# Layer-norm preamble rebalanced: squaring and part of the H scaling moved to GpSimd, with sign and pack work interleaved per quad

A Trainium2 kernel in raw Bass, reviewed for correctness before it was run.

## The reference

~~~python
import numpy as np
import jax
import jax.numpy as jnp
def _softmax(x, axis=-1):
    return jax.nn.softmax(x, axis=axis)
def _gelu(x):
    return jax.nn.gelu(x, approximate=True)
def _silu(x):
    return jax.nn.silu(x)
def _sigmoid(x):
    return jax.nn.sigmoid(x)
def _layernorm(x, axis=-1, eps=1e-05):
    m = jnp.mean(x, axis=axis, keepdims=True)
    v = jnp.var(x, axis=axis, keepdims=True)
    return (x - m) / jnp.sqrt(v + eps)
def _scatter_add(tgt, idx, src, axis=0):
    return tgt.at[idx].add(src)
def _segment_sum(src, seg, n):
    return jax.ops.segment_sum(src, seg, n)
kernel_name = 'mk_adj_preln_d1_adj_r2_3fd27f'
def setup_inputs(seed: int=0):
    np.random.seed(seed)
    _w = jnp.asarray
    def _rec_inputs():
        import jax
        import jax.numpy as jnp
        _gk = jax.random.key(seed)
        x = -9.29e-06 + 0.01 * jax.random.normal(jax.random.fold_in(_gk, 1), (8192, 128), jnp.float32)
        _a = jax.random.bernoulli(jax.random.fold_in(_gk, 2), 0.000976562, (8192, 8192))
        _af = _a.astype(jnp.float32)
        adj = _af
        return (x, adj)
    x, adj = _rec_inputs()
    def _L0_gnn_setup():
        import jax, jax.numpy as jnp
        import numpy as np
        N = 2048
        IN_C = 128
        OUT_C = 128
        H = 4
        D = OUT_C // H
        C_CURV = 1.0
        EPS = 1e-15
        MAX_TANH_ARG = 1.0 - 1e-05
        NEG_INF = -1e+30
        def logmap0(x, c):
            sqrt_c = jnp.sqrt(c)
            xn = jnp.maximum(jnp.linalg.norm(x, axis=-1, keepdims=True), EPS)
            arg = jnp.minimum(sqrt_c * xn, MAX_TANH_ARG)
            return jnp.arctanh(arg) * x / (sqrt_c * xn)
        def expmap0(v, c):
            sqrt_c = jnp.sqrt(c)
            vn = jnp.maximum(jnp.linalg.norm(v, axis=-1, keepdims=True), EPS)
            return jnp.tanh(sqrt_c * vn) * v / (sqrt_c * vn)
        key = jax.random.key(seed)
        k_x, k_adj, k_w, k_al, k_ar = jax.random.split(key, 5)
        x = 0.01 * jax.random.normal(k_x, (N, IN_C), dtype=jnp.float32)
        adj = (jax.random.uniform(k_adj, (N, N)) < 0.004).astype(jnp.float32)
        lim_w = float(np.sqrt(6.0 / (IN_C + OUT_C)))
        W = jax.random.uniform(k_w, (OUT_C, IN_C), minval=-lim_w, maxval=lim_w, dtype=jnp.float32)
        lim_a = float(np.sqrt(6.0 / (H + D)))
        a_l = jax.random.uniform(k_al, (H, D), minval=-lim_a, maxval=lim_a, dtype=jnp.float32)
        a_r = jax.random.uniform(k_ar, (H, D), minval=-lim_a, maxval=lim_a, dtype=jnp.float32)
        bias = jnp.zeros((OUT_C,), dtype=jnp.float32)
        return {'x': x, 'adj': adj, 'W': W, 'a_l': a_l, 'a_r': a_r, 'bias': bias}
    _L0_gnn_all = _L0_gnn_setup()
    _L0_gnn_in = {k: v for k, v in _L0_gnn_all.items() if k in ('W', 'a_l', 'a_r', 'bias')}
    del _L0_gnn_all
    return {'x': x, 'adj': adj, 'L0_gnn_W': _L0_gnn_in['W'], 'L0_gnn_a_l': _L0_gnn_in['a_l'], 'L0_gnn_a_r': _L0_gnn_in['a_r'], 'L0_gnn_bias': _L0_gnn_in['bias']}
def reference(x, adj, L0_gnn_W, L0_gnn_a_l, L0_gnn_a_r, L0_gnn_bias):
    import jax
    import jax.numpy as jnp
    def _L0_gnn_ref(x, adj, W, a_l, a_r, bias):
        import jax, jax.numpy as jnp
        import numpy as np
        N = 2048
        IN_C = 128
        OUT_C = 128
        H = 4
        D = OUT_C // H
        C_CURV = 1.0
        EPS = 1e-15
        MAX_TANH_ARG = 1.0 - 1e-05
        NEG_INF = -1e+30
        def logmap0(x, c):
            sqrt_c = jnp.sqrt(c)
            xn = jnp.maximum(jnp.linalg.norm(x, axis=-1, keepdims=True), EPS)
            arg = jnp.minimum(sqrt_c * xn, MAX_TANH_ARG)
            return jnp.arctanh(arg) * x / (sqrt_c * xn)
        def expmap0(v, c):
            sqrt_c = jnp.sqrt(c)
            vn = jnp.maximum(jnp.linalg.norm(v, axis=-1, keepdims=True), EPS)
            return jnp.tanh(sqrt_c * vn) * v / (sqrt_c * vn)
        n = x.shape[0]
        x_tan = logmap0(x, C_CURV)
        h = (x_tan @ W.T).reshape(n, H, D)
        e_l = jnp.einsum('nhd,hd->nh', h, a_l)
        e_r = jnp.einsum('nhd,hd->nh', h, a_r)
        logits = e_l[:, None, :] + e_r[None, :, :]
        logits = jax.nn.leaky_relu(logits, negative_slope=0.2)
        adj_hat = adj + jnp.eye(n, dtype=adj.dtype)
        mask = (adj_hat > 0)[:, :, None]
        logits = jnp.where(mask, logits, NEG_INF)
        attn = jax.nn.softmax(logits, axis=1)
        out = jnp.einsum('ijh,jhd->ihd', attn, h).reshape(n, -1)
        out = out + bias
        out = jax.nn.silu(out)
        return expmap0(out, C_CURV)
    h = jnp.maximum(_layernorm(x, axis=-1), 0.0)
    x = x + _L0_gnn_ref(h, adj, L0_gnn_W, L0_gnn_a_l, L0_gnn_a_r, L0_gnn_bias)
    return x
_drawn_inputs = setup_inputs
def setup_inputs(seed=0):
    import zlib
    import numpy as np
    out = dict(_drawn_inputs(seed))
    spreads = {'L0_gnn_bias': (0.0, 0.1)}
    factors = {}
    for name, (base, spread) in spreads.items():
        noise = np.random.default_rng([zlib.crc32(name.encode()), seed]).standard_normal(out[name].shape)
        drawn = base * np.exp(spread * noise) if base else spread * noise
        out[name] = jnp.asarray(drawn.astype(out[name].dtype))
    for name, factor in factors.items():
        out[name] = (out[name] * factor).astype(out[name].dtype)
    return out
~~~

## The kernel before

This version passed the check below.

Parts that the change does not touch are left out, as marked.

~~~python
from contextlib import ExitStack
import concourse.bass as bass
from concourse import mybir
P = 128
ALU = mybir.AluOpType
ACT = mybir.ActivationFunctionType
AX = mybir.AxisListType.X
F32 = mybir.dt.float32
BF16 = mybir.dt.bfloat16
I32 = mybir.dt.int32
U32 = mybir.dt.uint32
HEADS = 4
BITS = 8
SEG = 64
SLOTS = 24
NEAR = 12
OCT = 8
ROUNDS = SLOTS // 8
PEEL = 3
CHUNK = 2048
MAX_TANH_ARG = 1.0 - 1e-05
EPS_LN = 1e-05
EPS_NORM = 1e-15
NEG = -1e30
class Steps:
    def __init__(self, eng, sem, base=0, apart=False):
        self.eng, self.sem, self.base, self.n, self.apart = eng, sem, base, 0, apart
    def done(self, ins):
# ... lines 29 to 34 left out
def build(nc, x, adj, W, a_l, a_r, bias, ident_d, packw_d, posrow_d, onesrow_d, selfid_d, headsel_d, colid_d, ltri_d, allones_d, iota_e_d, out):
    N, D = x.shape
    T = N // P
    PAIRS = T // 2
    WORDS = N // BITS
    NCH = N // CHUNK
    BPC = CHUNK // WORDS
    NSEG = WORDS // SEG
    CANDS = NSEG * 8
    HD = D // HEADS
    ROW = D + HEADS
    RW = ROW + HEADS
    PIECE = 16
    NPIECE = T // PIECE
    QUADS = T // 4
    EXPO = 127 * WORDS
    ENTRIES = PEEL * SLOTS
    N_WORDS, N_DEC, N_ATT, N_VL, N_VATT, N_MERGE = 21, 74, 4, 10, 4, 10
    N_POL = 6
    POLISH = (1, 2, 3, 4, 5)
    POLISH_ACT = (1, 2, 3, 4, 6)
    EARLY = (0, 1, 2)
    OVER = SLOTS - NEAR
    AHEAD = 7
    RING = 3
    FREE = 2
    table = nc.dram_tensor("table", (N, ROW), F32, kind="Internal").ap()
    with ExitStack() as ctx:
        def sb(name, shape, dt=F32):
            return ctx.enter_context(nc.sbuf_tensor(name, shape, dt))
        def ps(name, shape, dt=F32):
            return ctx.enter_context(nc.psum_tensor(name, shape, dt))
        def sem(name):
            return ctx.enter_context(nc.semaphore(name))
        ident = sb("ident", [P, P])
        packw = sb("packw", [P, BITS, P], BF16)
        posrow = sb("posrow", [3, WORDS], BF16)
        onesrow = sb("onesrow", [3, P], BF16)
        selfid = sb("selfid", [P, T])
        headsel = sb("headsel", [P, HEADS])
# ... lines 75 to 79 left out
        X = sb("X", [P, T, D])
        H = sb("H", [P, T, RW])
        adjbuf = sb("adjbuf", [P, 2, NCH, CHUNK])
        signs = sb("signs", [P, NCH, CHUNK], BF16)
        GG = sb("GG", [P, RING * NEAR, ROW])
        G = GG[:, :, :].rearrange("p (b k) r -> p b k r", b=RING)
        GV = G[:, OCT % RING, :, :]
# ... lines 87 to 177 left out
        acc, part = kept[:, 2, :], kept[:, 3, :]
        keys = ps("keys", [P, 2, WORDS])
        po = ps("po", [P, 2, 512])
        pt = ps("pt", [P, 2, 512])
        x_landed = [sem(f"x_landed{i}") for i in range(NPIECE)]
        w_landed = sem("w_landed")
        const_landed = sem("const_landed")
        adj_landed = [sem(f"adj_landed{i}") for i in range(2 * NCH)]
        cleared = sem("cleared")
        tiny_set = sem("tiny_set")
        w_turned = sem("w_turned")
        a_spread = sem("a_spread")
        waug_ready = sem("waug_ready")
        means_ready = sem("means_ready")
        centred = sem("centred")
        squared = sem("squared")
        relu_ready = sem("relu_ready")
        sq_read = sem("sq_read")
        turned = sem("turned")
        rT_ready = sem("rT_ready")
        h_done = sem("h_done")
        h_read = sem("h_read")
        prep_step = sem("prep_step")
        stat_ready = sem("stat_ready")
        root_ready = sem("root_ready")
        arg_ready = sem("arg_ready")
        logs_ready = sem("logs_ready")
        scaled = sem("scaled")
        table_stored = sem("table_stored")
        signed = sem("signed")
        packed = sem("packed")
        keys_read = sem("keys_read")
        dec_step = sem("dec_step")
        lists_ready = sem("lists_ready")
        gathered = [sem(f"gathered{b}") for b in range(RING)]
        att_step = sem("att_step")
        dens_made = sem("dens_made")
        logits_ready = sem("logits_ready")
# ... lines 216 to 275 left out
        slow_stored = sem("slow_stored")
        out_ready = sem("out_ready")
        out_stored = sem("out_stored")
        SPAN = PIECE * D
        GGflat = GG[:, :, :].rearrange("p k r -> p (k r)")
        halves = (kept_o[:, :, :, :].rearrange("p a t c -> p (a t c)"), GGflat)
        def centred_piece(b):
            return halves[b][:, 0:SPAN].rearrange("p (t c) -> p t c", c=D)
        squares = GGflat[:, SPAN:2 * SPAN].rearrange("p (t c) -> p t c", c=D)
        x_t = x.rearrange("(t p) c -> p t c", p=P)
        out_t = out.rearrange("(t p) c -> p t c", p=P)
        table_t = table.rearrange("(t p) c -> p t c", p=P)
        def along(ap, n):
            return ap.unsqueeze(2).broadcast_to([ap.shape[0], ap.shape[1], n])
        colid = adjbuf[:, 1, :, :].rearrange("p c n -> p (c n)")
        slow_keys = adjbuf[:, 0, :, :].rearrange("p c n -> p (c n)")
        slow_own = G[:, 1, 0, :]
        slow_x, slow_out = kept[:, 0, :], kept[:, 1, :]
        MAXROUNDS = N // 8
        def any_flagged(eng):
            eng.wait_ge(any_ready, 1)
            eng.nop(nofuse=True)
            return eng.value_load(anyi[0:1, 0:1], min_val=0, max_val=T)
        def control(eng, t):
            eng.wait_ge(ctl_ready, t + 1)
# ... lines 301 to 303 left out
            base = eng.value_load(ctl[0:1, bass.ds(t, 1), 2], min_val=0, max_val=T * MAXROUNDS)
            return flag, rank, base
        def round_count(eng, t, rank):
            eng.wait_ge(rounds_ready, rank + 1)
# ... lines 308 to 316 left out
        def _(sp):
            def load_adj(t, b, c):
                sp.dma_start(adjbuf[:, b, c, :], adj[bass.ds(t * P, P), c * CHUNK:(c + 1) * CHUNK]) \
                    .then_inc(adj_landed[b * NCH + c], 16)
            for i in range(NPIECE):
                sp.dma_start(X[:, i * PIECE:(i + 1) * PIECE, :], x_t[:, i * PIECE:(i + 1) * PIECE, :]) \
# ... lines 323 to 328 left out
            for dst, src in ((packw[:, :, :], packw_d), (posrow[:, :], posrow_d), (onesrow[:, :], onesrow_d),
                             (selfid[:, :], selfid_d), (ltri[:, :], ltri_d), (allones[:, :], allones_d),
                             (iota_e[:, :], iota_e_d),
                             (biasb[:, :], bias.unsqueeze(0).broadcast_to([P, D]))):
                sp.dma_start(dst, src).then_inc(const_landed, 16)
            for t in range(2):
                for c in range(NCH):
                    load_adj(t, t, c)
            with sp.Fori(1, PAIRS) as pair:
                for b in range(2):
                    for c in range(NCH):
                        sp.wait_ge(signed, pair * (2 * NCH) + (b * NCH + c + 1 - 2 * NCH))
                        load_adj(pair * 2 + b, b, c)
            with sp.If(any_flagged(sp) > 0):
# ... lines 343 to 351 left out
                        sp.wait_ge(slow_out_ready, rank + 1)
                        sp.dma_start(out[bass.ds(t * P, P), :], slow_out).then_inc(slow_stored, 16)
                        sp.wait_ge(slow_stored, rank * 16 + 16)
                        sp.nop(nofuse=True)
            sp.wait_ge(out_stored, 16 * (T // OCT))
        @block.gpsimd
        def _(pool):
            nc.gpsimd.memset(GGflat[:, :], 0.0).then_inc(cleared, 1)
            pool.wait_ge(cleared, 1)
            for i in range(NPIECE):
                here = slice(i * PIECE, (i + 1) * PIECE)
                pool.wait_ge(means_ready, i + 1)
                if i >= 2:
                    pool.wait_ge(turned, (i - 1) * (PIECE // 4))
                nc.gpsimd.tensor_tensor(centred_piece(i % 2), X[:, here, :], along(mean[:, here], D), ALU.subtract) \
                    .then_inc(centred, 1)
            for i in range(NPIECE):
                pool.wait_ge(scaled, i + 1)
                pool.dma_start(table_t[:, i * PIECE:(i + 1) * PIECE, :], H[:, i * PIECE:(i + 1) * PIECE, 0:ROW]) \
                    .then_inc(table_stored, 16)
            pool.wait_ge(table_stored, 16 * NPIECE)
            def fetch(buf, index, done):
                for k in range(NEAR):
                    nc.gpsimd.indirect_dma_start(
                        buf[:, k, :], None, table, bass.IndirectOffsetOnAxis(ap=index[:, k:k + 1], axis=0),
                        bounds_check=N - 1, oob_is_err=False).then_inc(done, 16)
            with pool.Fori(0, T // OCT) as g:
                for i in range(OCT):
                    if i % 4 == 0:
                        pool.wait_ge(lists_ready, g * 2 + (i // 4 + 1))
                    if i == RING - 1:
                        pool.wait_ge(vsummed, g + 1)
                    else:
                        pool.wait_ge(summed, g * OCT + (i - RING + (1 if i >= RING else 2) + FREE))
                    pool.nop(nofuse=True)
                    fetch(G[:, i % RING, :, :], idx[:, i // 4, i % 4, :], gathered[i % RING])
                pool.wait_ge(vlists_ready, g + 1)
                pool.wait_ge(summed, g * OCT + (OCT - RING + 1 + FREE))
                pool.nop(nofuse=True)
                fetch(GV, vidx[:, :], gathered[OCT % RING])
            with pool.If(any_flagged(pool) > 0):
                with pool.Fori(0, T) as t:
                    flag, rank, base = control(pool, t)
                    with pool.If(flag > 0):
                        count = round_count(pool, t, rank)
                        for r in round_loop(pool, count):
                            with pool.If(r < count):
                                pool.wait_ge(round_lists, base + r + 1)
                                pool.nop(nofuse=True)
                                for k in range(8):
                                    nc.gpsimd.indirect_dma_start(
                                        G[:, 0, k, :], None, table,
                                        bass.IndirectOffsetOnAxis(ap=idx8[:, k:k + 1], axis=0),
                                        bounds_check=N - 1, oob_is_err=False).then_inc(round_gathered, 16)
        @block.scalar
        def _(act):
            def sign(t, b, first=False, chunks=range(NCH)):
                for c in chunks:
                    act.wait_ge(adj_landed[b * NCH + c], (t - b) * 8 + 16)
                    if not first:
                        act.wait_ge(packed, t * NCH + (c + 1 - NCH))
                    nc.scalar.activation(signs[:, c, :], adjbuf[:, b, c, :], ACT.Sign, bias=neg_tiny[:, :]) \
                        .then_inc(signed, 1)
            def keep(quad):
                act.wait_ge(h_done, quad + 1)
                for j in range(2):
                    last = nc.scalar.copy(H[:, 4 * quad + 2 * j:4 * quad + 2 * j + 2, :],
                                          po[:, j, 0:2 * RW].rearrange("p (t c) -> p t c", c=RW))
                last.then_inc(h_read, 1)
            act.wait_ge(tiny_set, 1)
            for i in range(NPIECE):
                act.wait_ge(centred, i + 1)
                if i:
                    act.wait_ge(sq_read, 2 * i)
                else:
                    act.wait_ge(cleared, 1)
                nc.scalar.activation(squares, centred_piece(i % 2), ACT.Square).then_inc(squared, 1)
                act.wait_ge(relu_ready, i + 1)
                act.wait_ge(sq_read, 2 * i + 1)
                nc.scalar.activation(squares, centred_piece(i % 2), ACT.Square).then_inc(squared, 1)
                for j in range(PIECE // 4):
                    quad = i * (PIECE // 4) + j
                    act.wait_ge(turned, quad + 1)
                    if quad >= 2:
                        act.wait_ge(h_done, quad - 1)
                    nc.scalar.copy(rT[:, quad % 2, :], pt[:, quad % 2, :]).then_inc(rT_ready, 1)
                    if quad:
                        keep(quad - 1)
                if i in EARLY:
                    sign(EARLY.index(i), EARLY.index(i) % 2, i == EARLY[0])
            keep(QUADS - 1)
            act.wait_ge(stat_ready, 1)
            nc.scalar.activation(root[:, :, :], stat[:, :, :], ACT.Sqrt).then_inc(root_ready, 1)
            act.wait_ge(arg_ready, 1)
            nc.scalar.activation(sm[:, 2, :], sm[:, 1, :], ACT.Ln, bias=1.0, scale=1.0).then_inc(logs_ready, 1)
            nc.scalar.activation(sm[:, 3, :], sm[:, 1, :], ACT.Ln, bias=1.0, scale=-1.0).then_inc(logs_ready, 1)
            def keep_sums(g, j):
                if j == 0:
                    act.wait_ge(merged, g + 1)
                act.wait_ge(summed, g * OCT + (j + 1 + FREE))
                nc.scalar.copy(kept[:, j, :], po[:, j % 2, 0:D]).then_inc(sums_kept, 1)
            def polish(g, part):
                if part == 0:
                    act.wait_ge(o_ready, g)
                    nc.scalar.activation(eo[:, :, :], o[:, :, :], ACT.Exp, scale=-1.0).then_inc(silu_step, 1)
                    act.wait_ge(silu_step, g * 2 - 1)
                    nc.scalar.activation(eo[:, :, :], eo[:, :, :], ACT.Ln, bias=1.0).then_inc(silu_step, 1)
                    act.wait_ge(silu_step, g * 2)
                    nc.scalar.activation(eo[:, :, :], eo[:, :, :], ACT.Exp, scale=-1.0).then_inc(expo_ready, 1)
                elif part == 1:
                    act.wait_ge(silu_ready, g)
                    nc.scalar.activation(eo[:, :, :], o[:, :, :], ACT.Square).then_inc(o_squared, 1)
                elif part == 2:
                    act.wait_ge(norms_ready, g)
                    nc.scalar.activation(root8[:, :], nrm[:, :], ACT.Sqrt).then_inc(norms_rooted, 1)
                elif part == 3:
                    act.wait_ge(norms_kept, g)
                    nc.scalar.activation(tanh8[:, :], norm8[:, :], ACT.Tanh).then_inc(tanh_ready, 1)
# ... lines 470 to 476 left out
            def octet(g, first, last):
                for j in range(OCT):
# ... lines 479 to 481 left out
                    if j > 1:
                        keep_sums(g, j - 1)
                    ahead = (t + AHEAD + 1, (j + AHEAD + 1) % 2, False)
                    if not last:
                        sign(*ahead, range(NCH // 2))
                    if j == 0 and not first:
                        scales(g - 1)
                    if not last:
                        sign(*ahead, range(NCH // 2, NCH))
                    if j == 1:
                        keep_sums(g, 0)
                    if not first and j in POLISH_ACT:
                        polish(g, POLISH_ACT.index(j))
                    if j == 4:
                        for h in range(2):
                            act.wait_ge(place_turned, g * 2 + (h + 1))
                            nc.scalar.copy(placeT[:, 4 * h:4 * h + 4, :].rearrange("p t e -> p (t e)"),
                                           pt[:, 0, :]).then_inc(placeT_ready, 1)
                keep_sums(g, OCT - 1)
                act.wait_ge(vlogits_ready, g + 1)
                nc.scalar.activation(vprob[:, :, :], vlg[:, :, :], ACT.Exp).then_inc(vprobs_ready, 1)
            act.nop(nofuse=True).then_inc(sums_kept, FREE)
            for t in range(len(EARLY), AHEAD + 1):
                sign(t, t % 2)
            octet(0, True, False)
            with act.Fori(1, T // OCT - 1) as g:
                octet(g, False, False)
            octet(T // OCT - 1, False, True)
            scales(T // OCT - 1)
            for n in range(len(POLISH)):
                polish(T // OCT, n)
            with act.If(any_flagged(act) > 0):
                with act.Fori(0, T) as t:
                    flag, rank, base = control(act, t)
                    with act.If(flag > 0):
# ... lines 517 to 521 left out
                        act.wait_ge(slow_o, rank + 1)
                        nc.scalar.activation(eo[:, 0, :], o[:, 0, :], ACT.Exp, scale=-1.0).then_inc(slow_expo, 1)
                        act.wait_ge(slow_nrm, rank + 1)
                        nc.scalar.activation(root8[:, 0:1], nrm[:, 0:1], ACT.Sqrt).then_inc(slow_root, 1)
# ... lines 526 to 528 left out
        def _(pe):
            pe.wait_ge(w_landed, 16 * 5)
            nc.tensor.transpose(pt[:, 0, 0:P], wraw[:, :], ident[:, :]).then_inc(w_turned, 1)
            pe.wait_ge(a_spread, 1)
            nc.tensor.matmul(pt[:, 1, 0:2 * HEADS], wraw[:, :], ablk[:, :], start=True, stop=True) \
                .then_inc(w_turned, 1)
            pe.wait_ge(waug_ready, 1)
            def turn(quad, b, first):
                pe.wait_ge(relu_ready, quad // (PIECE // 4) + 1)
                if not first:
                    pe.wait_ge(rT_ready, quad - 1)
                for j in range(4):
                    tt = (quad % (PIECE // 4)) * 4 + j
                    last = nc.tensor.transpose(pt[:, b, j * P:(j + 1) * P],
                                               centred_piece(quad // (PIECE // 4) % 2)[:, tt, :], ident[:, :])
                last.then_inc(turned, 1)
            def project(quad, b):
                pe.wait_ge(rT_ready, quad + 1)
                if quad:
                    pe.wait_ge(h_read, quad)
                for j in range(4):
                    last = nc.tensor.matmul(po[:, j // 2, (j % 2) * RW:(j % 2 + 1) * RW],
                                            rT[:, b, j * P:(j + 1) * P], waug[:, :], start=True, stop=True)
                last.then_inc(h_done, 1)
            def pack(t, b):
                if not isinstance(t, int) or t >= 2:
                    pe.wait_ge(keys_read, t - 1)
                for half in range(WORDS // 512):
                    nc.tensor.matmul(keys[:, b, half * 512:(half + 1) * 512], onesrow[:, :],
                                     posrow[:, half * 512:(half + 1) * 512], start=True, stop=False)
                for c in range(NCH):
                    pe.wait_ge(signed, t * NCH + (c + 1))
                    for k in range(BPC):
                        for half in range(WORDS // 512):
                            at = k * WORDS + half * 512
                            last = nc.tensor.matmul(keys[:, b, half * 512:(half + 1) * 512],
                                                    packw[:, c * BPC + k, :], signs[:, c, at:at + 512],
                                                    start=False, stop=(c * BPC + k == BITS - 1))
                    last.then_inc(packed, 1)
            turn(0, 0, True)
            for quad in range(QUADS):
                if quad + 1 < QUADS:
                    turn(quad + 1, (quad + 1) % 2, quad + 1 < 2)
                project(quad, quad % 2)
                if (quad + 1) % (PIECE // 4) == 0 and quad // (PIECE // 4) in EARLY:
                    if quad // (PIECE // 4) == EARLY[0]:
                        pe.wait_ge(const_landed, 16 * 8)
                    pack(EARLY.index(quad // (PIECE // 4)), EARLY.index(quad // (PIECE // 4)) % 2)
            pe.wait_ge(h_read, QUADS)
            def sums(t, b, r):
                pe.wait_ge(sums_kept, t + (FREE - 1))
                pe.wait_ge(weighted, t + 1)
                for k in range(NEAR):
                    nc.tensor.matmul(po[:, b, 0:D], ident[:, :], G[:, r, k, 0:D], start=(k == 0), stop=False)
                nc.tensor.matmul(po[:, b, 0:D], ident[:, :], selfp[:, b, :], start=False, stop=True) \
                    .then_inc(summed, 1)
            def ranks(g):
                pe.wait_ge(merged, g + 1)
                pe.wait_ge(more_made, g * 2 + 2)
                nc.tensor.matmul(pt[:, 1, 0:OCT], ltri[:, :], more[:, :], start=True, stop=False)
                for j in range(OCT - 1):
                    nc.tensor.matmul(pt[:, 1, j + 1:OCT], allones[:, :],
                                     more[:, j:j + 1].broadcast_to([P, OCT - 1 - j]), start=False, stop=False)
                nc.tensor.matmul(pt[:, 1, 0:OCT], allones[:, :], zeros[:, :], start=False, stop=True) \
                    .then_inc(ranked, 1)
            def overflow_lists(g):
                pe.wait_ge(placed, g + 1)
                for j in range(OCT):
                    last = nc.tensor.matmul(pt[:, 1, 16:16 + OVER + HEADS], place[:, j, :], far[:, j, :],
                                            start=(j == 0), stop=(j == OCT - 1))
                last.then_inc(far_moved, 1)
# ... lines 600 to 612 left out
            def send_back(g):
                pe.wait_ge(vres_ready, g + 1)
                pe.wait_ge(sums_kept, g * OCT + (OCT + FREE))
                for j in range(OCT):
                    nc.tensor.matmul(po[:, 1, j * 2 * HEADS:(j + 1) * 2 * HEADS], placeT[:, j, :],
                                     vres[:, D:D + 2 * HEADS], start=True, stop=True)
                for j in range(OCT):
                    last = nc.tensor.matmul(pt[:, j // 4, (j % 4) * D:(j % 4 + 1) * D], placeT[:, j, :], vres[:, 0:D],
                                            start=True, stop=True)
                last.then_inc(sent_back, 1)
            def octet(g, first, last):
                for j in range(OCT):
                    if j == 0 and not first:
                        send_back(g - 1)
                    if j == 1 and not first:
                        pe.wait_ge(back_kept, g)
                    sums(g * OCT + j, j % 2, j % RING)
                    if not last:
                        pack(g * OCT + (j + AHEAD + 1), (j + AHEAD + 1) % 2)
                    if j == 3:
                        ranks(g)
                    if j == 4:
                        overflow_lists(g)
                overflow_sums(g)
            for t in range(len(EARLY), AHEAD + 1):
                pack(t, t % 2)
            pe.nop(nofuse=True).then_inc(summed, FREE)
            pe.nop(nofuse=True).then_inc(vsummed, 1)
            octet(0, True, False)
            with pe.Fori(1, T // OCT - 1) as g:
                octet(g, False, False)
            octet(T // OCT - 1, False, True)
            send_back(T // OCT - 1)
            pe.wait_ge(main_done, 1)
            nc.tensor.matmul(po[0:1, 0, 0:T], ones[:, :], rowflag[:, :], start=True, stop=True) \
                .then_inc(flags_counted, 1)
            with pe.If(any_flagged(pe) > 0):
                with pe.Fori(0, T) as t:
                    flag, rank, _ = control(pe, t)
                    with pe.If(flag > 0):
                        pe.wait_ge(degrees_ready, rank + 1)
                        nc.tensor.matmul(po[0:1, 1, 0:P], degree[:, :], ident[:, :], start=True, stop=True) \
                            .then_inc(degrees_turned, 1)
        @block.vector
        def _(dve):
            V = nc.vector
# ... lines 659 to 666 left out
            V.tensor_copy(waug[:, 0:D], pt[:, 0, 0:P])
            V.tensor_copy(waug[:, D:RW], pt[:, 1, 0:2 * HEADS]).then_inc(waug_ready, 1)
            dve.wait_ge(cleared, 1)
            def topk(steps, dst, src, spare, imm):
                for phase in range(2 * ROUNDS - 1):
# ... lines 672 to 684 left out
                    if phase % 2:
                        src = spare
            def extract(t, i, b):
                dve.wait_ge(packed, t * NCH + NCH)
                dve.nop(nofuse=True)
                for s in range(NSEG):
                    last = V.max(cand[:, i, 8 * s:8 * s + 8], keys[:, b, s * SEG:(s + 1) * SEG])
                last.then_inc(keys_read, 1)
            def decode_words(quad):
                dec = Steps(dve, dec_step, quad * N_DEC)
                dve.wait_ge(keys_read, quad * 4 + 4)
                dec.done(V.tensor_reduce(over4[:, :, 0:1], cand[:, :, 7:CANDS:8], AX, ALU.max))
                topk(dec, words, cand, cand2, -1.0)
                assert dec.n == N_WORDS, dec.n
            def decode_lists(quad, q, at):
# ... lines 700 to 733 left out
                V.tensor_scalar(idx[:, q, :, :], idxf[:, :, :], -1.0, None, ALU.add).then_inc(lists_ready, 1)
                e_l = H[:, bass.ds(quad * 4, 4), ROW:RW]
                dec.done(V.tensor_copy(maskel[:, q, :, :, :], e_l.unsqueeze(2).broadcast_to([P, 4, NEAR, HEADS])))
                dec.done(V.tensor_reduce(over[:, bass.ds(quad * 4, 4)], over4[:, :, :], AX, ALU.max))
                dec.done(V.tensor_copy(far[:, at:at + 4, 0:OVER], topc[:, :, NEAR:SLOTS]))
                dec.done(V.tensor_copy(far[:, at:at + 4, OVER:OVER + HEADS], e_l))
# ... lines 740 to 742 left out
                flatel = maskel[:, q, :, :, :].rearrange("p t k h -> p (t k) h")
                step(V.tensor_tensor(flatel, flatel, along(pen[:, :, :].rearrange("p t k -> p (t k)"), HEADS),
                                     ALU.add))
                assert dec.n == N_DEC, dec.n
            def means(i):
                here = slice(i * PIECE, (i + 1) * PIECE)
                dve.wait_ge(x_landed[i], 16)
                st.done(V.tensor_reduce(mean[:, here], X[:, here, :], AX, ALU.add))
                st.wait()
                V.tensor_scalar(mean[:, here], mean[:, here], 1.0 / D, None, ALU.mult).then_inc(means_ready, 1)
            def stats(i):
                here = slice(i * PIECE, (i + 1) * PIECE)
                piece = centred_piece(i % 2)
                dve.wait_ge(squared, 2 * i + 1)
                V.tensor_reduce(stat[:, 0, here], squares, AX, ALU.add).then_inc(sq_read, 1)
                V.tensor_scalar(piece, piece, 0.0, None, ALU.max).then_inc(relu_ready, 1)
                if i + 2 < NPIECE:
                    means(i + 2)
                dve.wait_ge(squared, 2 * i + 2)
                V.tensor_reduce(stat[:, 1, here], squares, AX, ALU.add).then_inc(sq_read, 1)
            means(0)
            means(1)
            stats(0)
            stats(1)
            dve.nop(nofuse=True).then_inc(merged, 1)
            dve.wait_ge(const_landed, 16 * 8)
            extract(0, 0, 0)
            stats(2)
            extract(1, 1, 1)
            stats(3)
            def small(ins):
                st.done(ins)
                st.wait()
            dve.wait_ge(sq_read, 2 * NPIECE)
            V.tensor_scalar(stat[:, 0, :], stat[:, 0, :], 1.0 / D, EPS_LN, ALU.mult, ALU.add).then_inc(stat_ready, 1)
            dve.wait_ge(root_ready, 1)
            extract(2, 2, 0)
            rstd, arg, lp, lm, n, a2, poly, tmp = root[:, 0, :], sm[:, 1, :], sm[:, 2, :], sm[:, 3, :], sm[:, 0, :], sm[:, 4, :], sm[:, 5, :], sm[:, 6, :]
            small(V.reciprocal(rstd, rstd))
            small(V.tensor_tensor(n, root[:, 1, :], rstd, ALU.mult))
            small(V.tensor_scalar(n, n, EPS_NORM, None, ALU.max))
            V.tensor_scalar(arg, n, MAX_TANH_ARG, None, ALU.min).then_inc(arg_ready, 1)
            dve.wait_ge(arg_ready, 1)
            small(V.tensor_tensor(a2, arg, arg, ALU.mult))
            small(V.tensor_scalar(poly, a2, 1.0 / 9, 1.0 / 7, ALU.mult, ALU.add))
            for c in (1.0 / 5, 1.0 / 3, 1.0):
                small(V.tensor_tensor(poly, poly, a2, ALU.mult))
                small(V.tensor_scalar(poly, poly, c, None, ALU.add))
            small(V.tensor_tensor(poly, poly, arg, ALU.mult))
            dve.wait_ge(logs_ready, 2)
            small(V.tensor_tensor(lp, lp, lm, ALU.subtract))
            small(V.tensor_scalar(lp, lp, 0.5, None, ALU.mult))
            small(V.tensor_tensor(poly, poly, lp, ALU.subtract))
            small(V.tensor_scalar(tmp, arg, 0.1, None, ALU.is_lt))
            small(V.tensor_tensor(poly, poly, tmp, ALU.mult))
            small(V.tensor_tensor(lp, lp, poly, ALU.add))
            small(V.reciprocal(n, n))
            small(V.tensor_tensor(lp, lp, n, ALU.mult))
            small(V.tensor_tensor(lp, lp, rstd, ALU.mult))
            dve.wait_ge(h_read, QUADS)
            for i in range(NPIECE):
                here = slice(i * PIECE, (i + 1) * PIECE)
                V.tensor_tensor(H[:, here, :], H[:, here, :], along(lp[:, here], RW), ALU.mult).then_inc(scaled, 1)
            extract(3, 3, 1)
            dve.wait_ge(scaled, NPIECE)
            small(V.tensor_tensor(selfl[:, :, :], H[:, :, D:ROW], H[:, :, ROW:RW], ALU.add))
            small(V.scalar_tensor_tensor(selfl[:, :, :], selfl[:, :, :], 0.2, selfl[:, :, :], ALU.mult, ALU.max))
            decode_words(0)
            decode_lists(0, 0, 0)
            for t in range(4, AHEAD):
                extract(t, t % 4, t % 2)
            def weigh_logits(g, j, at):
                t, b = g * OCT + j, j % 2
                att = Steps(dve, att_step, t * N_ATT)
                def step(ins):
                    att.done(ins)
                    att.wait()
                L = lg[:, b, :, :]
# ... lines 821 to 824 left out
                step(V.scalar_tensor_tensor(near, near, 0.2, near, ALU.mult, ALU.max))
                step(V.tensor_reduce(rowmax[:, at, :], L.rearrange("p k h -> p h k"), AX, ALU.max))
                V.tensor_tensor(L, L, rowmax[:, at:at + 1, :].broadcast_to([P, NEAR + 1, HEADS]),
                                ALU.subtract).then_inc(logits_ready, 1)
                assert att.n == N_ATT
            def weigh_rows(g, j, at):
# ... lines 831 to 837 left out
                V.tensor_tensor(selfp[:, b, :].rearrange("p (h d) -> p h d", h=HEADS),
                                H[:, bass.ds(t, 1), 0:D].rearrange("p u (h d) -> p (u h) d", h=HEADS),
                                along(pr[:, NEAR, :], HD), ALU.mult).then_inc(weighted, 1)
                V.tensor_reduce(den[:, at, :], pr.rearrange("p k h -> p h k"), AX, ALU.add).then_inc(dens_made, 1)
            def overflow_lists(g):
                vl = Steps(dve, vl_step, g * N_VL)
# ... lines 844 to 893 left out
            def overflow_done(g):
                dve.wait_ge(vatt_step, g * N_VATT + N_VATT)
                dve.wait_ge(vsummed, g + 2)
                V.tensor_copy(vres[:, 0:D], pt[:, 0, 0:D]).then_inc(vres_ready, 1)
            def flat(ap):
                return ap.rearrange("p t h -> p (t h)")
            m1, m2 = m12[:, 0, :, :], m12[:, 1, :, :]
            c1, c2 = c12[:, 0, :, :], c12[:, 1, :, :]
            N_MAXIMA = 2
# ... lines 903 to 938 left out
            def polish(g, part):
# ... lines 940 to 953 left out
                elif part == 2:
                    dve.wait_ge(o_squared, g)
                    V.tensor_reduce(nrm[:, :], eo[:, :, :], AX, ALU.add).then_inc(norms_ready, 1)
                elif part == 3:
                    dve.wait_ge(norms_rooted, g)
# ... lines 959 to 1017 left out
            def slow_tile(t, rank, base):
                SLOW, ROUND = 12, 19
# ... lines 1020 to 1043 left out
                for r in round_loop(dve, count):
                    with dve.If(r < count):
# ... lines 1046 to 1059 left out
                        L = lg8[:, 0:8, :]
# ... lines 1061 to 1098 left out
                tstep(V.tensor_tensor(eo[:, 1, :], z, z, ALU.mult))
                V.tensor_reduce(nrm[:, 0:1], eo[:, 1, :], AX, ALU.add).then_inc(slow_nrm, 1)
                dve.wait_ge(slow_root, rank + 1)
                V.tensor_scalar(norm8[:, 0:1], root8[:, 0:1], EPS_NORM, None, ALU.max).then_inc(slow_norm, 1)
# ... lines 1103 to 1128 left out
def kernel(x, adj, L0_gnn_W, L0_gnn_a_l, L0_gnn_a_r, L0_gnn_bias):
# ... lines 1130 to 1133 left out
    N = 8192
    W = N // BITS
# ... lines 1136 to 1153 left out
    for name, a in arrays.items():
        a = np.ascontiguousarray(a)
        feed[f"in_{name}"] = a
        args.append(nc.dram_tensor(f"in_{name}", a.shape, mybir.dt.from_np(a.dtype), kind="ExternalInput").ap())
    args.append(nc.dram_tensor("out", (N, P), F32, kind="ExternalOutput").ap())
# ... lines 1159 to 1162 left out
~~~

## The change

The preamble kept ScalarE busy with squares while four adjacency tiles waited to be signed and packed. Squares of the centred and clipped rows now run on GpSimd, with the unused last piece of `H` as a second scratch buffer. ScalarE and TensorE take one adjacency chunk per projected quad, so four tiles are packed when the projection ends. GpSimd also scales half of `H`, and VectorE pulls `extract(3, 3, 1)` and `decode_words(0)` ahead of the logmap chain.

~~~diff
--- before.py
+++ after.py
@@ -52,9 +52,9 @@
     N_WORDS, N_DEC, N_ATT, N_VL, N_VATT, N_MERGE = 21, 74, 4, 10, 4, 10
     N_POL = 6
     POLISH = (1, 2, 3, 4, 5)
     POLISH_ACT = (1, 2, 3, 4, 6)
-    EARLY = (0, 1, 2)
+    V_PIECES = 2
     OVER = SLOTS - NEAR
     AHEAD = 7
     RING = 3
     FREE = 2
@@ -189,11 +189,13 @@
         a_spread = sem("a_spread")
         waug_ready = sem("waug_ready")
         means_ready = sem("means_ready")
         centred = sem("centred")
-        squared = sem("squared")
+        centred_squared = sem("centred_squared")
+        relu_squared = sem("relu_squared")
         relu_ready = sem("relu_ready")
-        sq_read = sem("sq_read")
+        centred_summed = sem("centred_summed")
+        relu_summed = sem("relu_summed")
         turned = sem("turned")
         rT_ready = sem("rT_ready")
         h_done = sem("h_done")
         h_read = sem("h_read")
@@ -202,8 +204,10 @@
         root_ready = sem("root_ready")
         arg_ready = sem("arg_ready")
         logs_ready = sem("logs_ready")
         scaled = sem("scaled")
+        scaled_pool = sem("scaled_pool")
+        factors_ready = sem("factors_ready")
         table_stored = sem("table_stored")
         signed = sem("signed")
         packed = sem("packed")
         keys_read = sem("keys_read")
@@ -281,8 +285,13 @@
         halves = (kept_o[:, :, :, :].rearrange("p a t c -> p (a t c)"), GGflat)
         def centred_piece(b):
             return halves[b][:, 0:SPAN].rearrange("p (t c) -> p t c", c=D)
         squares = GGflat[:, SPAN:2 * SPAN].rearrange("p (t c) -> p t c", c=D)
+        def relu_squares(i):
+            if i == NPIECE - 1:
+                return squares
+            return H[:, (NPIECE - 1) * PIECE:T, :].rearrange("p t c -> p (t c)")[:, 0:SPAN] \
+                .rearrange("p (t c) -> p t c", c=D)
         x_t = x.rearrange("(t p) c -> p t c", p=P)
         out_t = out.rearrange("(t p) c -> p t c", p=P)
         table_t = table.rearrange("(t p) c -> p t c", p=P)
         def along(ap, n):
@@ -357,19 +366,52 @@
         @block.gpsimd
         def _(pool):
             nc.gpsimd.memset(GGflat[:, :], 0.0).then_inc(cleared, 1)
             pool.wait_ge(cleared, 1)
-            for i in range(NPIECE):
+            def centre(i):
                 here = slice(i * PIECE, (i + 1) * PIECE)
                 pool.wait_ge(means_ready, i + 1)
                 if i >= 2:
                     pool.wait_ge(turned, (i - 1) * (PIECE // 4))
                 nc.gpsimd.tensor_tensor(centred_piece(i % 2), X[:, here, :], along(mean[:, here], D), ALU.subtract) \
                     .then_inc(centred, 1)
+            def square_centred(i):
+                pool.wait_ge(centred, i + 1)
+                if i:
+                    pool.wait_ge(centred_summed, i)
+                piece = centred_piece(i % 2)
+                nc.gpsimd.tensor_tensor(squares, piece, piece, ALU.mult).then_inc(centred_squared, 1)
+            def square_clipped(i):
+                pool.wait_ge(relu_ready, i + 1)
+                if i == NPIECE - 1:
+                    pool.wait_ge(centred_summed, i + 1)
+                elif i:
+                    pool.wait_ge(relu_summed, i)
+                piece = centred_piece(i % 2)
+                nc.gpsimd.tensor_tensor(relu_squares(i), piece, piece, ALU.mult).then_inc(relu_squared, 1)
+            centre(0)
+            square_centred(0)
+            centre(1)
             for i in range(NPIECE):
-                pool.wait_ge(scaled, i + 1)
+                square_clipped(i)
+                if i + 1 < NPIECE:
+                    square_centred(i + 1)
+                if i + 2 < NPIECE:
+                    centre(i + 2)
+            def store(i):
                 pool.dma_start(table_t[:, i * PIECE:(i + 1) * PIECE, :], H[:, i * PIECE:(i + 1) * PIECE, 0:ROW]) \
                     .then_inc(table_stored, 16)
+            pool.wait_ge(factors_ready, 1)
+            pool.wait_ge(h_read, QUADS)
+            for n, i in enumerate(range(V_PIECES, NPIECE)):
+                here = slice(i * PIECE, (i + 1) * PIECE)
+                nc.gpsimd.tensor_tensor(H[:, here, :], H[:, here, :], along(sm[:, 3, here], RW), ALU.mult) \
+                    .then_inc(scaled_pool, 1)
+                pool.wait_ge(scaled_pool, n + 1)
+                store(i)
+            for i in range(V_PIECES):
+                pool.wait_ge(scaled, i + 1)
+                store(i)
             pool.wait_ge(table_stored, 16 * NPIECE)
             def fetch(buf, index, done):
                 for k in range(NEAR):
                     nc.gpsimd.indirect_dma_start(
@@ -418,34 +460,23 @@
                     last = nc.scalar.copy(H[:, 4 * quad + 2 * j:4 * quad + 2 * j + 2, :],
                                           po[:, j, 0:2 * RW].rearrange("p (t c) -> p t c", c=RW))
                 last.then_inc(h_read, 1)
             act.wait_ge(tiny_set, 1)
-            for i in range(NPIECE):
-                act.wait_ge(centred, i + 1)
-                if i:
-                    act.wait_ge(sq_read, 2 * i)
-                else:
-                    act.wait_ge(cleared, 1)
-                nc.scalar.activation(squares, centred_piece(i % 2), ACT.Square).then_inc(squared, 1)
-                act.wait_ge(relu_ready, i + 1)
-                act.wait_ge(sq_read, 2 * i + 1)
-                nc.scalar.activation(squares, centred_piece(i % 2), ACT.Square).then_inc(squared, 1)
-                for j in range(PIECE // 4):
-                    quad = i * (PIECE // 4) + j
-                    act.wait_ge(turned, quad + 1)
-                    if quad >= 2:
-                        act.wait_ge(h_done, quad - 1)
-                    nc.scalar.copy(rT[:, quad % 2, :], pt[:, quad % 2, :]).then_inc(rT_ready, 1)
-                    if quad:
-                        keep(quad - 1)
-                if i in EARLY:
-                    sign(EARLY.index(i), EARLY.index(i) % 2, i == EARLY[0])
+            for quad in range(QUADS):
+                act.wait_ge(turned, quad + 1)
+                if quad >= 2:
+                    act.wait_ge(h_done, quad - 1)
+                nc.scalar.copy(rT[:, quad % 2, :], pt[:, quad % 2, :]).then_inc(rT_ready, 1)
+                if quad:
+                    keep(quad - 1)
+                t = quad // NCH
+                sign(t, t % 2, t == 0, (quad % NCH,))
             keep(QUADS - 1)
             act.wait_ge(stat_ready, 1)
             nc.scalar.activation(root[:, :, :], stat[:, :, :], ACT.Sqrt).then_inc(root_ready, 1)
             act.wait_ge(arg_ready, 1)
-            nc.scalar.activation(sm[:, 2, :], sm[:, 1, :], ACT.Ln, bias=1.0, scale=1.0).then_inc(logs_ready, 1)
-            nc.scalar.activation(sm[:, 3, :], sm[:, 1, :], ACT.Ln, bias=1.0, scale=-1.0).then_inc(logs_ready, 1)
+            nc.scalar.activation(sm[:, 3, :], sm[:, 1, :], ACT.Ln, bias=1.0, scale=1.0).then_inc(logs_ready, 1)
+            nc.scalar.activation(sm[:, 2, :], sm[:, 1, :], ACT.Ln, bias=1.0, scale=-1.0).then_inc(logs_ready, 1)
             def keep_sums(g, j):
                 if j == 0:
                     act.wait_ge(merged, g + 1)
                 act.wait_ge(summed, g * OCT + (j + 1 + FREE))
@@ -500,9 +531,9 @@
                 keep_sums(g, OCT - 1)
                 act.wait_ge(vlogits_ready, g + 1)
                 nc.scalar.activation(vprob[:, :, :], vlg[:, :, :], ACT.Exp).then_inc(vprobs_ready, 1)
             act.nop(nofuse=True).then_inc(sums_kept, FREE)
-            for t in range(len(EARLY), AHEAD + 1):
+            for t in range(QUADS // NCH, AHEAD + 1):
                 sign(t, t % 2)
             octet(0, True, False)
             with act.Fori(1, T // OCT - 1) as g:
                 octet(g, False, False)
@@ -549,15 +580,16 @@
                 for j in range(4):
                     last = nc.tensor.matmul(po[:, j // 2, (j % 2) * RW:(j % 2 + 1) * RW],
                                             rT[:, b, j * P:(j + 1) * P], waug[:, :], start=True, stop=True)
                 last.then_inc(h_done, 1)
-            def pack(t, b):
-                if not isinstance(t, int) or t >= 2:
-                    pe.wait_ge(keys_read, t - 1)
-                for half in range(WORDS // 512):
-                    nc.tensor.matmul(keys[:, b, half * 512:(half + 1) * 512], onesrow[:, :],
-                                     posrow[:, half * 512:(half + 1) * 512], start=True, stop=False)
-                for c in range(NCH):
+            def pack(t, b, chunks=range(NCH)):
+                if 0 in chunks:
+                    if not isinstance(t, int) or t >= 2:
+                        pe.wait_ge(keys_read, t - 1)
+                    for half in range(WORDS // 512):
+                        nc.tensor.matmul(keys[:, b, half * 512:(half + 1) * 512], onesrow[:, :],
+                                         posrow[:, half * 512:(half + 1) * 512], start=True, stop=False)
+                for c in chunks:
                     pe.wait_ge(signed, t * NCH + (c + 1))
                     for k in range(BPC):
                         for half in range(WORDS // 512):
                             at = k * WORDS + half * 512
@@ -569,12 +601,11 @@
             for quad in range(QUADS):
                 if quad + 1 < QUADS:
                     turn(quad + 1, (quad + 1) % 2, quad + 1 < 2)
                 project(quad, quad % 2)
-                if (quad + 1) % (PIECE // 4) == 0 and quad // (PIECE // 4) in EARLY:
-                    if quad // (PIECE // 4) == EARLY[0]:
-                        pe.wait_ge(const_landed, 16 * 8)
-                    pack(EARLY.index(quad // (PIECE // 4)), EARLY.index(quad // (PIECE // 4)) % 2)
+                if quad == 0:
+                    pe.wait_ge(const_landed, 16 * 8)
+                pack(quad // NCH, quad // NCH % 2, (quad % NCH,))
             pe.wait_ge(h_read, QUADS)
             def sums(t, b, r):
                 pe.wait_ge(sums_kept, t + (FREE - 1))
                 pe.wait_ge(weighted, t + 1)
@@ -633,9 +664,9 @@
                         ranks(g)
                     if j == 4:
                         overflow_lists(g)
                 overflow_sums(g)
-            for t in range(len(EARLY), AHEAD + 1):
+            for t in range(QUADS // NCH, AHEAD + 1):
                 pack(t, t % 2)
             pe.nop(nofuse=True).then_inc(summed, FREE)
             pe.nop(nofuse=True).then_inc(vsummed, 1)
             octet(0, True, False)
@@ -752,15 +783,15 @@
                 V.tensor_scalar(mean[:, here], mean[:, here], 1.0 / D, None, ALU.mult).then_inc(means_ready, 1)
             def stats(i):
                 here = slice(i * PIECE, (i + 1) * PIECE)
                 piece = centred_piece(i % 2)
-                dve.wait_ge(squared, 2 * i + 1)
-                V.tensor_reduce(stat[:, 0, here], squares, AX, ALU.add).then_inc(sq_read, 1)
+                dve.wait_ge(centred_squared, i + 1)
+                V.tensor_reduce(stat[:, 0, here], squares, AX, ALU.add).then_inc(centred_summed, 1)
                 V.tensor_scalar(piece, piece, 0.0, None, ALU.max).then_inc(relu_ready, 1)
                 if i + 2 < NPIECE:
                     means(i + 2)
-                dve.wait_ge(squared, 2 * i + 2)
-                V.tensor_reduce(stat[:, 1, here], squares, AX, ALU.add).then_inc(sq_read, 1)
+                dve.wait_ge(relu_squared, i + 1)
+                V.tensor_reduce(stat[:, 1, here], relu_squares(i), AX, ALU.add).then_inc(relu_summed, 1)
             means(0)
             means(1)
             stats(0)
             stats(1)
@@ -772,13 +803,16 @@
             stats(3)
             def small(ins):
                 st.done(ins)
                 st.wait()
-            dve.wait_ge(sq_read, 2 * NPIECE)
+            dve.wait_ge(centred_summed, NPIECE)
+            dve.wait_ge(relu_summed, NPIECE)
             V.tensor_scalar(stat[:, 0, :], stat[:, 0, :], 1.0 / D, EPS_LN, ALU.mult, ALU.add).then_inc(stat_ready, 1)
             dve.wait_ge(root_ready, 1)
             extract(2, 2, 0)
-            rstd, arg, lp, lm, n, a2, poly, tmp = root[:, 0, :], sm[:, 1, :], sm[:, 2, :], sm[:, 3, :], sm[:, 0, :], sm[:, 4, :], sm[:, 5, :], sm[:, 6, :]
+            extract(3, 3, 1)
+            decode_words(0)
+            rstd, arg, lp, lm, n, a2, poly, tmp = root[:, 0, :], sm[:, 1, :], sm[:, 3, :], sm[:, 2, :], sm[:, 0, :], sm[:, 4, :], sm[:, 5, :], sm[:, 6, :]
             small(V.reciprocal(rstd, rstd))
             small(V.tensor_tensor(n, root[:, 1, :], rstd, ALU.mult))
             small(V.tensor_scalar(n, n, EPS_NORM, None, ALU.max))
             V.tensor_scalar(arg, n, MAX_TANH_ARG, None, ALU.min).then_inc(arg_ready, 1)
@@ -797,18 +831,18 @@
             small(V.tensor_tensor(poly, poly, tmp, ALU.mult))
             small(V.tensor_tensor(lp, lp, poly, ALU.add))
             small(V.reciprocal(n, n))
             small(V.tensor_tensor(lp, lp, n, ALU.mult))
-            small(V.tensor_tensor(lp, lp, rstd, ALU.mult))
+            V.tensor_tensor(lp, lp, rstd, ALU.mult).then_inc(factors_ready, 1)
+            dve.wait_ge(factors_ready, 1)
             dve.wait_ge(h_read, QUADS)
-            for i in range(NPIECE):
+            for i in range(V_PIECES):
                 here = slice(i * PIECE, (i + 1) * PIECE)
                 V.tensor_tensor(H[:, here, :], H[:, here, :], along(lp[:, here], RW), ALU.mult).then_inc(scaled, 1)
-            extract(3, 3, 1)
-            dve.wait_ge(scaled, NPIECE)
+            dve.wait_ge(scaled, V_PIECES)
+            dve.wait_ge(scaled_pool, NPIECE - V_PIECES)
             small(V.tensor_tensor(selfl[:, :, :], H[:, :, D:ROW], H[:, :, ROW:RW], ALU.add))
             small(V.scalar_tensor_tensor(selfl[:, :, :], selfl[:, :, :], 0.2, selfl[:, :, :], ALU.mult, ALU.max))
-            decode_words(0)
             decode_lists(0, 0, 0)
             for t in range(4, AHEAD):
                 extract(t, t % 4, t % 2)
             def weigh_logits(g, j, at):
~~~

## The check

The check is the build for the chip, then a run in the instruction-level simulator with its race detector on. The run must end, and the outputs must be finite and agree with the reference within bounds. The ways it can end:

A. it passes
B. a data race: two accesses to the same memory (SBUF, PSUM or DRAM) that nothing orders, a PSUM bank conflict among them
C. a semaphore race: a wait that different increments can meet, or an increment or clear that is not ordered with a wait and can change what the wait sees
D. deadlock or hang: instructions wait on each other for ever, whether the build finds the cycle, the simulator stops, or the run times out
E. NaN or inf turns up in an output or on the way
F. wrong values: finite, but they differ from the reference by more than the check allows
G. a read of memory that was never written or still holds another tile's data, or an access out of bounds
H. the build refuses the kernel: no space, an operand or instruction that the hardware rules do not allow, or a check of the builder such as low-precision accumulation
I. the chip stops the program with an error

## The review, before the run

Sizes used: T=64, NPIECE=4, QUADS=16, NCH=4, SPAN=2048, RW=136.

**`H[48:64]` as scratch.** Pool writes it in `square_clipped(0..2)` and DVE reduces it.
- Each reuse waits `relu_summed, i`.
- ScalarE first overwrites it in `keep(12)`, which needs `h_done` 13. That needs `turn(12)`, which needs `relu_ready` 4.
- `relu_ready` 4 comes from `stats(3)`, behind the reduce of `relu_squares(2)` in DVE order. The old code already lets a later completion cover earlier ones (`last.then_inc(keys_read, 1)`).
- Earlier `keep` calls touch only tiles 0..47. The flat view holds 2176 elements and 2048 are used, all written before the reduce. Safe.

**`squares`.** `square_centred(i)` waits `centred_summed, i`. `square_clipped(3)` waits `centred_summed` 4. Readers wait `centred_squared` and `relu_squared`. Safe.

**Centred pieces.** The DVE clip waits `centred_squared, i + 1`, so Pool has finished reading the unclipped rows. `centre(2)` and `centre(3)` wait `turned` 4 and 8, which covers the transposes.
- Pool's own read in `square_clipped(i)` comes before `centre(i + 2)` only by Pool program order; no wait reaches `relu_squared`.
- This is a same-engine write after read. Each Q7 core serves the same partitions in both instructions and runs them in order. It should hold, but the detector's view of it is the main race doubt.

**Deadlock.**
- PE at quad q needs `rT_ready` q+1, `h_read` q and `signed` q+1. ScalarE at quad q needs `turned` q+1, `h_done` q and `packed` q-3. All come from earlier steps.
- `turn(8)` needs `stats(2)`, behind `extract(0)` and `packed` 4, supplied at quad 3.
- `turn(12)` needs `stats(3)`, behind `extract(1)` and `packed` 8, supplied at quad 7.
- `pack(2)` and `pack(3)` need `keys_read` 1 and 2, both available by then.
- `pack(4)` and `pack(5)` need `extract(2)` and `extract(3)`, which follow `root_ready` and wait on nothing later.
- Pool blocks in `centre(3)` on `turned` 8, which needs `relu_ready` no higher than 2. No cycle.

**Chunk order.** `t = quad // NCH`, chunk `quad % NCH`: `signed` and `packed` still rise in tile-major order. The SP reload waits and `adj_landed` targets stay valid. Both later loops start at 4.

**PSUM.** A keys group now stays open across transposes and projections. Those write `pt` and `po`, in other banks than `keys`. `start=True` runs only when `0 in chunks`; stop still falls on `c * BPC + k == BITS - 1`. Reuse of `keys[:, b]` waits `keys_read`.

**H scaling.** Pool waits `factors_ready` and `h_read` 16 and writes tiles 32..63; DVE writes 0..31. Each store waits on its producer. DVE waits `scaled` 2 and `scaled_pool` 2 before `selfl`. `table_stored` still totals 64.

**Log rows.** `sm[:, 3, :]` holds ln(1+arg) and `sm[:, 2, :]` ln(1-arg). `lp` and `lm` are swapped to match, so the sign is right. Pool reads the final `lp` row.

**Moved decode.** `decode_words(0)` waits `keys_read` 4, met by `extract(3)`. Its counter `dec_step` is separate from `prep_step`. `words` and `over4` must now survive the logmap chain, and `root` must survive the decode. Their allocations are not shown; an alias among them would give wrong numbers.

**Builder rules.** GpSimd touches SBUF only. Its broadcast operand has the form `centre` already used. Four extra semaphores are a small addition. Squares by multiplication are numerically harmless.

The place that deserves the least trust is the Pool sequence `square_clipped(i)` to `centre(i + 2)`. The hidden storage behind `decode_words(0)` is next.

Chances: A 66%, B 15%, C 2%, D 4%, E 2%, F 7%, G 2%, H 2%, I 0%.

Forecast: A

## The result

The version failed with a data race.

~~~text
RaceCondition: Single-core race (core 0)
WRITE(kept_o) without proper synchronization with prior op READ(kept_o) which is Pool instruction #10, but this WRITE is only synchronized with Pool instructions through #9.
Prior Instruction I-275 :  PL TensorTensor wait:S[relu_ready]>=1 out=[dt.float32@H_set+6528:[[8704, 128], [1, 2048]]] in=[dt.float32@kept_o_set:[[2048, 128], [1, 2048]], dt.float32@kept_o_set:[[2048, 128], [1, 2048]]] op=AluOpType.mult  update:S[relu_squared]++1
Current Instruction I-281 :  PL TensorTensor wait:S[turned]>=4 out=[dt.float32@kept_o_set:[[2048, 128], [1, 2048]]] in=[dt.float32@X_set+4096:[[8192, 128], [1, 2048]], dt.float32@mean_set+32:[[64, 128], [1, 16], [0, 128]]] op=AluOpType.subtract  update:S[centred]++1
~~~

## The repair

A later version passed the same check. Against the failing version:

~~~diff
--- before.py
+++ after.py
@@ -366,18 +366,19 @@
         @block.gpsimd
         def _(pool):
             nc.gpsimd.memset(GGflat[:, :], 0.0).then_inc(cleared, 1)
             pool.wait_ge(cleared, 1)
             def centre(i):
                 here = slice(i * PIECE, (i + 1) * PIECE)
                 pool.wait_ge(means_ready, i + 1)
                 if i >= 2:
                     pool.wait_ge(turned, (i - 1) * (PIECE // 4))
+                    pool.wait_ge(relu_squared, i - 1)
                 nc.gpsimd.tensor_tensor(centred_piece(i % 2), X[:, here, :], along(mean[:, here], D), ALU.subtract) \
                     .then_inc(centred, 1)
             def square_centred(i):
                 pool.wait_ge(centred, i + 1)
                 if i:
                     pool.wait_ge(centred_summed, i)
                 piece = centred_piece(i % 2)
                 nc.gpsimd.tensor_tensor(squares, piece, piece, ALU.mult).then_inc(centred_squared, 1)
             def square_clipped(i):
~~~

## Why

**Which instructions collided.** The prior instruction is `square_clipped(0)`. It waits `S[relu_ready]>=1`, its output starts at `H_set+6528`, which is 48 × 136 (tile 48 of `H`), and both inputs are `kept_o` from offset 0, which is `centred_piece(0)`. The current instruction is `centre(2)`. It waits `S[turned]>=4`, reads `X_set+4096` (2 × 2048, piece 2) and writes `kept_o` from offset 0, because `centred_piece(2 % 2)` is the same half. So `centre(2)` overwrites the rows that `square_clipped(0)` reads.

**Pool's order of issue.** It is `centre(0)`, `square_centred(0)`, `centre(1)`, `square_clipped(0)`, `square_centred(1)`, `centre(2)`.

**What `centre(2)` and the instruction before it wait for:**
- `pool.wait_ge(turned, (i - 1) * (PIECE // 4))` asks for 4. The transposes follow `relu_ready` 1, and the VectorE clip behind that follows `centred_squared` 1. This chain reaches back to `square_centred(0)`.
- `pool.wait_ge(means_ready, i + 1)` asks for 3. `means(2)` runs inside `stats(0)`, before `dve.wait_ge(relu_squared, i + 1)`, so it does not carry the clipped square either.
- `square_centred(1)` waits `centred` 2, which covers `centre(1)`, and `centred_summed` 1, which again comes before the clipped square.

None of these chains contains an increment of `relu_squared`. Only Pool's own program order separates the read from the write, and the detector does not accept that. This matches its words that the write is synchronised only through Pool instruction #9 while the read is #10.

**Why the earlier version passed.** The clipped square ran on ScalarE, ahead of the `rT` copies. `turn(3)` waits `rT_ready` 2, so `turned` 4 implied that ScalarE had gone past the square. The single wait on `turned` therefore covered both the transposes and the square. Moving the square to Pool removed that path and left the wait unchanged.

**Same gap at `centre(3)`.** It overwrites the piece that `square_clipped(1)` reads. `turned` 8 and `means_ready` 4 reach only `relu_squared` 1, because both come before `stats(1)` waits for 2. This follows from the code; the run stopped at the first report.

**The repair.** The one added line is `pool.wait_ge(relu_squared, i - 1)`. For i = 2 it asks for 1, posted by `square_clipped(0)`; for i = 3 it asks for 2, posted by `square_clipped(1)`. Pool alone increments `relu_squared`, and both instructions stand earlier in Pool's order, so the wait is unambiguous and cannot deadlock. It waits for the completion of the reading instruction, so it is a real ordering and does more than quiet the checker. The repair diff contains no other change, and the repaired version passed.

**Not settled.** No run shows whether wrong bytes would have been read. The rest of the change (the `H` scratch, the interleaved packs, the swapped log rows) was in place when the repaired version passed.

## On a chip

Probably only the checker objects, though nothing shown tests this pair on hardware. The Trainium skill's GPSIMD Engine Reference says each Q7 core serves its own 16 partitions and starts the next instruction once its share of the last is finished; the stale reads it reports are of partitions another core wrote. Here both instructions are elementwise over the same partitions, so each core overwrites only rows it has itself read.

## The review in hindsight

The review named the cause but chose A. It singled out `square_clipped(i)` to `centre(i + 2)`, stated that "no wait reaches `relu_squared`", called it the place of least trust, and gave B 15%.

The step that went wrong is "It should hold, but the detector's view of it is the main race doubt." An argument about how the Q7 cores behave was allowed to stand in for an ordering line, although the check being forecast includes a race detector. Having found that no semaphore chain orders the two accesses, the review had an open suspicion and no line of code to close it.

Two things in the code argued for B. The same Pool stream already waits on its own results, as in `pool.wait_ge(centred, i + 1)` in `square_centred`; that is a read after a write, but it shows program order was not being relied on for that pair.

The review also did not ask what had ordered this pair before the change. The old clipped square ran on ScalarE ahead of the `rT_ready` increments, and `turn(3)` waits for two of those before `turned` reaches 4. Tracing that path would have shown that moving the square deleted a semaphore ordering and left only Pool's program order in its place.

Its other clearances raised no report, and the repaired version passed with that code unchanged.

## What to carry to other kernels

When an operation moves to another engine, list every buffer it reads and find what ordered that read before the next overwrite. The order may have come from the old engine's later increments passing through a third engine, and it disappears with the move. Two GpSimd instructions that read and then overwrite a buffer needed a semaphore path under this race detector; this run does not test such pairs on the other engines. A GpSimd pair like this one, two elementwise instructions of which the second overwrites a buffer that it does not itself read, found to have only program order between them should be forecast as a race under this check, whatever the hardware would do.
